# A change to a kernel

A Trainium2 kernel in raw Bass for eight cores. Each change is traced through the code before it is run; then its result is given, and at the end why.

## The inputs

From the reference program:

~~~python
kernel_name = 'mk_sandwich_d2_jaxref_r8_2bdd86'
~~~

The reference program's inputs, by name, type and shape, before any split over the cores:

~~~text
L0_attn_x: float32 [8, 512, 128]
L0_attn_Wq: float32 [128, 128]
L0_attn_gq: float32 [128]
L0_attn_bq: float32 [128]
L0_attn_Wk: float32 [128, 128]
L0_attn_gk: float32 [128]
L0_attn_bk: float32 [128]
L0_attn_Wv: float32 [128, 128]
L0_attn_gv: float32 [128]
L0_attn_bv: float32 [128]
L0_attn_Wp: float32 [128, 128]
L0_attn_bp: float32 [128]
L0_ffn_gate_w: float32 [16, 128]
L0_ffn_w1: float32 [16, 64, 128]
L0_ffn_w2: float32 [16, 128, 64]
L0_ffn_sfc1: float32 [256, 128]
L0_ffn_sfc2: float32 [256, 128]
L0_ffn_sfc3: float32 [128, 256]
L1_attn_W_Q: float32 [128, 128]
L1_attn_W_K: float32 [128, 128]
L1_attn_W_V: float32 [128, 128]
L1_attn_W_K_prime: float32 [128, 128]
L1_attn_W_O: float32 [128, 128]
L1_attn_alpha: float32 []
L1_ffn_wqkv: float32 [2, 128, 1536]
L1_ffn_q_scale: float32 [2, 64]
L1_ffn_k_scale: float32 [2, 64]
L1_ffn_wo: float32 [2, 512, 128]
L1_ffn_ln_g: float32 [2, 128]
L1_ffn_ln_b: float32 [2, 128]
L1_ffn_w1: float32 [2, 128, 682]
L1_ffn_b1: float32 [2, 682]
L1_ffn_w2: float32 [2, 341, 128]
L1_ffn_b2: float32 [2, 128]
~~~

## The kernel

This version passes the check below. Parts that the changes do not touch are left out, as marked.

~~~python
from contextlib import ExitStack
import numpy as np
import concourse.bass as bass
from concourse import mybir
ALU = mybir.AluOpType
ACT = mybir.ActivationFunctionType
AX = mybir.AxisListType
F32 = mybir.dt.float32
F32R = mybir.dt.float32r
BF16 = mybir.dt.bfloat16
U32 = mybir.dt.uint32
P = 128
B, N, D = 8, 512, 128
T = N // P
TILES = B * T
REST = TILES - T
CHUNKS = 4
CHUNK = REST // CHUNKS
EPS = 1e-5
NEG = -1e30
EXPERTS, HID_E, SHARED = 16, 64, 256
UNITS = SHARED // P + EXPERTS * HID_E // P
HEADS, HD = 16, 8
G = HEADS // 4
LAYERS, LH, LD = 2, 8, 64
INNER = LH * LD
PAIRS = LH // 2
BACK = 64
HID_F = 341
FF = [(0, 128), (128, 128), (256, HID_F - 256)]
def build(nc, x, wl0, gb, bp, gate, ew_a, ew_u, ew_d, wl1, alpha, wqkv, qks, wo, lngb, fw1, fb1, fw2, fb2,
          c_mat, c_sel, c_band, c_small, c_rot, out):
    ctx = ExitStack()
    with ctx:
        def sb(name, shape, dt=F32):
            return ctx.enter_context(nc.sbuf_tensor(name, shape, dt))
        def signal(name):
            return ctx.enter_context(nc.semaphore(name))
        ps = ctx.enter_context(nc.psum_tensor("ps", [P, 8, 512], F32))
        arena = ctx.enter_context(nc.sbuf_tensor("arena", [P, 8192], F32))
        arena2 = ctx.enter_context(nc.sbuf_tensor("arena2", [P, TILES * (D + 1)], F32))
        def part(start, *dims, arena=arena):
            names = "abcdef"[:len(dims)]
            size = int(np.prod(dims))
            flat = arena[:, start:start + size]
            if len(dims) == 1:
                return flat
            return flat.rearrange(f"p ({' '.join(names)}) -> p {' '.join(names)}", **dict(zip(names, dims)))
# ... lines 49 to 74 left out
        small = sb("small", [P, 81])
        half_neg = small[:, 0:16]
        iota = small[:, 16:32]
        one_at_hd, zero = small[:, 48:80], small[:, 80:81]
# ... lines 79 to 93 left out
        sig = part(2048, 3, N, arena=arena2)
        x_in = sb("x_in", [P, T, D])
        xa = sb("xa", [P, T, D])
        xb = sb("xb", [P, T, D])
        xc = xa
        o_rows = sb("o_rows", [P, T, D])
        xn = sb("xn", [P, T, D])
        xT = sb("xT", [P, N])
        hT = sb("hT", [P, N])
        y = x_in
        ln_st = sb("ln_st", [P, T, 6])
        ln_mv = sb("ln_mv", [P, T, 2])
        ln_ve = sb("ln_ve", [P, T])
        ln_rs = sb("ln_rs", [P, T])
        ln_nm = sb("ln_nm", [P, T])
        logit = sb("logit", [P, T, EXPERTS])
        top_v = sb("top_v", [P, T, 8])
        top_i = sb("top_i", [P, T, 8], U32)
        top_if = sb("top_if", [P, T, 2])
        top_d = sb("top_d", [P, T])
        top_w = sb("top_w", [P, 2, T])
        disp = sb("disp", [P, 4, T, EXPERTS])
        disp_p = sb("disp_p", [P, T, 3 * EXPERTS], BF16)
        disp_T = sb("disp_T", [3 * EXPERTS, N], BF16)
        act_h = sb("act_h", [P, 2, N])
        hid = sb("hid", [P, 2, N])
        cov = hid[:, 1, 0:D + 1]
        vv, vvw = hid[:, 0, 0:D], hid[:, 0, D:2 * D]
        rnd = sb("rnd", [P, 2, N], F32R)
        kz = sb("kz", [P, 2, 2, 4, N], F32R)
        q_max = sb("q_max", [P, 2, N], F32R)
# ... lines 125 to 132 left out
        o_nrm = sb("o_nrm", [P, 2, T * 4, HD])
        att = o_rows
        sq = part(0, 2, INNER)
        ssq = sb("ssq", [P, 2, LH])
# ... lines 137 to 144 left out
        v_loc = part(5120, T, INNER)
        rows_of = (y, o_rows, y)
        scratch = sb("scratch", [P, 1])
        half_st = sb("half_st", [P, 2, 2, 6])
# ... lines 149 to 181 left out
        s_var = signal("s_var")
        s_rstd = signal("s_rstd")
        s_rows = signal("s_rows")
# ... lines 185 to 188 left out
        a_var = signal("a_var")
        a_rstd = signal("a_rstd")
        a_rows = signal("a_rows")
# ... lines 192 to 262 left out
        FIRST_LOADS = [(mats[:], c_mat), (w0[:], wl0)]
        LOADS = {
# ... lines 265 to 272 left out
        FIRST_LOADED = 16 * len(FIRST_LOADS)
        LOADED = {use: 16 * len(loads) for use, loads in LOADS.items()}
        block = ctx.enter_context(nc.Block())
        STEPS = 2 * G
        STEP = 8
        EXP_AFTER = STEP + 4
        EXPS = STEP * STEPS
        BODIES = EXPS + EXP_AFTER + 5
        PROJECT_IN = {}
        for g in range(1, G):
            PROJECT_IN |= {16 * g - 13: 3 * g, 16 * g - 6: 3 * g + 1, 16 * g + 1: 3 * g + 2}
        ALL_SIX = -(-2 * (EXPS - EXP_AFTER) // 3) * 3
        def exp_bank(m):
            return m % 3 if m < ALL_SIX else (m - ALL_SIX) % 6
        KINDS = (1, 0, 2)
        def proj_bank(i):
            return i if i < 3 else 7
        ALL_PAIRS = T * PAIRS
        LAG = 2
        PROJECT = -2 * PAIRS + 2 - LAG
        TURN = PROJECT + 5
        OUTPUT = PAIRS + LAG + 1
        HALF_START = (2 * PAIRS + LAG + 2, 4 * PAIRS + LAG + 2)
        HALF_FF = (HALF_START[0] + 2, HALF_START[1] + 2)
        LEAD, LATE = 1 - PROJECT, -3
        LAST = HALF_FF[1] + 6
        LAYER_SLOTS = 29
        FIRST_PROBS = {max(0, PAIRS * t + TURN + 1 - LAG): t for t in range(T)}
        H2 = N // 2
        sum_bank, up_bank = (0, 7), (1, 3)
        def timetable():
            return [(l, s - l * LAYER_SLOTS) for s in range(-LEAD, (LAYERS - 1) * LAYER_SLOTS + LAST)
                    for l in range(LAYERS) if -LEAD <= s - l * LAYER_SLOTS < LAST]
        HALF_DONE = (HALF_FF[0] + 3, HALF_FF[1] + 4)
        def half_norm_no(l, h):
            return 5 + 2 * l + (h if l + 1 < LAYERS else 2 * h)
        def tile_in(n, first):
            t, r = divmod(n - first, PAIRS)
            return t if r == 0 and 0 <= t < T else None
        def wo_bank(t):
            return 1 if t < 2 else 7
        def turn_no(l, what, h):
            if what:
                return 5 + 4 * l + (2 if l + 1 < LAYERS else 1) * h
            return 3 + h if l == 0 else 2 + 4 * l + 2 * h
        def tiles_before(k):
            return T * (k - 1) if k <= 2 else 2 * T + 2 * (k - 3)
        def chunk_no(l, h, c):
            return 6 * l + 3 * h + c
        @block.sync
        def _(sp):
            def place_shifts(s):
                g, a = divmod(s, 2)
                sp.wait_ge(s_mT, s + 1)
                sp.wait_ge(s_qexp[a], 16 * (g + 1))
                sp.dma_start(q_exp[24 + a:P:32, a, :].bitcast(F32), mxT[:, a, :].bitcast(F32)).then_inc(s_shift[a], 16)
            def fill_keys(s):
                g, a = divmod(s, 2)
                sp.wait_ge(s_part, 3 * g + 1 + 2 * a)
                if g >= 2:
                    sp.wait_ge(s_exp, 2 * STEP * (s - 3))
                for j in range(4):
                    r = slice(32 * j, 32 * j + 32)
                    sp.dma_start(kz[r, g % 2, a, j, :].bitcast(F32), kk[r, a, :].bitcast(F32)).then_inc(s_fill[a], 16)
            def copy_queries(s):
                g, a = divmod(s, 2)
                if g >= 1:
                    sp.wait_ge(s_exp, 2 * STEP * (s - 1))
                sp.dma_start(q_exp[:, a, :].bitcast(F32), q_max[:, g % 2, :].bitcast(F32)).then_inc(s_qexp[a], 16)
            def store_out():
                for h in range(2):
                    half = slice(2 * h, 2 * h + 2)
                    sp.wait_ge(s_final, h + 1)
                    sp.dma_start(out_rows[:, half, :], xc[:, half, :]).then_inc(s_out, 16)
            sp.dma_start(x_in[:, :, :], x[:, 0:T, :]).then_inc(p_own, 16)
            for c in range(CHUNKS):
                r = slice(c * CHUNK, (c + 1) * CHUNK)
                sp.dma_start(x_rest[:, r, :], x[:, T + c * CHUNK:T + (c + 1) * CHUNK, :]).then_inc(p_rest[c], 16)
            for use, loads in LOADS.items():
                for dst, src in loads:
                    sp.dma_start(dst, src).then_inc(s_w[use], 16)
            fill_keys(0)
            for g in range(G):
# ... lines 356 to 365 left out
        def _(pool):
            pool.memset(xn_all[:, :, D:D + 1], 1.0).then_inc(p_one, 1)
            pool.wait_ge(s_small, 16)
            pool.wait_ge(p_var, 1)
            pool.tensor_tensor(ln_rs[:, :], ln_ve[:, :], half_neg[:, 0:T], ALU.pow).then_inc(p_rstd, 1)
            for c in range(CHUNKS):
                r = slice(c * CHUNK, (c + 1) * CHUNK)
                pool.wait_ge(p_var, c + 2)
                pool.tensor_tensor(r_rs[:, r], r_ve[:, r], half_neg[:, 0:CHUNK], ALU.pow)
                pool.drain()
                pool.tensor_tensor(r_nm[:, r], r_mv[:, r, 0], r_rs[:, r], ALU.mult)
                pool.drain()
                pool.tensor_scalar(r_nm[:, r], r_nm[:, r], -1.0, None, ALU.mult).then_inc(p_rstd, 1)
            pool.wait_ge(n_var, 1)
            pool.tensor_tensor(bn[:, 1, :], bn[:, 0, :], half_neg[:, 0:3], ALU.pow).then_inc(n_rstd, 1)
            pool.wait_ge(s_w["moe"], LOADED["moe"])
            pool.wait_ge(s_w0, FIRST_LOADED)
            pool.tensor_copy(ident_bf[:, :], ident)
            pool.tensor_copy(sel[:, :, :], sel_f[:, :, :]).then_inc(c_moe, 1)
            for k in range(1, 3):
                pool.wait_ge(a_var, k)
                pool.tensor_tensor(ln_rs[:, :], ln_ve[:, :], half_neg[:, 0:T], ALU.pow).then_inc(a_rstd, 1)
            pool.wait_ge(s_w["staged"], LOADED["staged"])
            pool.wait_ge(s_disp, 1)
            pool.memset(kz[:, :, :, :, :].bitcast(F32), 0.0)
            pool.memset(l_p[:, :, :], 0.0)
            pool.memset(waug[:, :, :, :, :, :], 0.0)
            pool.drain()
            pool.memset(hT[64:P, 0:1], 0.0)
            pool.drain().then_inc(s_zero, 1)
            for i in range(3):
                for r in range(3):
                    pool.tensor_copy(waug[:, i, :, :, r, :],
                                     w1_in[:, i, :].rearrange("p (g j d) -> p g j d", g=G, d=HD))
            pool.tensor_scalar(alpha_sb[:, 1:2], alpha_sb[:, 0:1], -1.0, 1.0, ALU.mult, ALU.add)
            pool.drain().then_inc(c_heads, 1)
            def rstd(k, m=T):
                pool.wait_ge(s_var, k)
                pool.tensor_tensor(ln_rs[:, 0:m], ln_ve[:, 0:m], half_neg[:, 0:m], ALU.pow).then_inc(s_rstd, 1)
            pool.tensor_tensor(v_aug[:, :, :, :].rearrange("p t h c -> p (t h) c"),
                               one_at_hd.unsqueeze(1).to_broadcast([P, T * HEADS, 32]),
                               zero.unsqueeze(2).to_broadcast([P, T * HEADS, 32]), ALU.add).then_inc(s_vone, 1)
            zero_b = zero.to_broadcast([P, LH // 2 * N])
            pool.tensor_tensor(q_bd[:, LH // 2:LH, :].rearrange("p h n -> p (h n)"), zero_b, zero_b, ALU.add)
            rstd(1)
            rstd(2)
            pool.tensor_copy(band[:, :, :], band_f[:, :, :])
            H = LD // 2
            for l in range(LAYERS):
                for i in range(2):
                    sc = qks_sb[:, l, i, :].unsqueeze(1).to_broadcast([P, T, LD])
                    pool.tensor_tensor(rot[:, l, 2 * i, :, :], rot_in[:, 2 * i, :, :], sc, ALU.mult)
                    for a in range(2):
                        pool.tensor_tensor(rot[:, l, 2 * i + 1, :, a * H:(a + 1) * H],
                                           rot_in[:, 2 * i + 1, :, a * H:(a + 1) * H],
                                           qks_sb[:, l, i, (1 - a) * H:(2 - a) * H].unsqueeze(1)
                                           .to_broadcast([P, T, H]), ALU.mult)
            pool.drain().then_inc(c_local, 1)
            pool.wait_ge(s_pv, 4 * STEPS)
            pool.tensor_tensor(q_bd[:, 0:LH // 2, :].rearrange("p h n -> p (h n)"), zero_b, zero_b, ALU.add)\
                .then_inc(s_qzero, 1)
            rstd(3)
            rstd(4)
            def inverse_norms(l, t, c):
                pool.wait_ge(l_ss, l * T + t + 1)
                pool.tensor_tensor(rn[:, t, c, :], ssq[:, c, :], half_neg[:, 0:LH], ALU.pow)\
                    .then_inc((l_rnq, l_rnk)[c], 1)
            def q_rows(l, t):
                i = l * T + t + 1
                pool.wait_ge(l_qprod, i)
                if i >= 2:
                    pool.wait_ge(l_qps, i - 1)
                pool.tensor_tensor(qk_rows[:, 0, :], rq[:, 0, :], rq[:, 1, :], ALU.add).then_inc(l_qrow, 1)
            def norm_probs(l, n):
                t, a = divmod(n, PAIRS)
                lo = P if t == 0 else BACK
                r = slice(2 * a, 2 * a + 2)
                pool.wait_ge(l_r, l * ALL_PAIRS + n + 1)
                pool.tensor_tensor(l_p[:, r, lo:2 * P], l_p[:, r, lo:2 * P],
                                   l_rec[:, r].unsqueeze(2).to_broadcast([P, 2, 2 * P - lo]), ALU.mult)\
                    .then_inc(l_pn, 1)
            for l, n in timetable():
# ... lines 448 to 458 left out
                if n in HALF_START:
                    rstd(half_norm_no(l, HALF_START.index(n)), 2)
                if l == LAYERS - 1 and n in HALF_DONE:
                    rstd(half_norm_no(l, HALF_DONE.index(n)) + 1, 2)
        @block.scalar
        def _(act):
            act.dma_start(small[:], c_small).then_inc(s_small, 16)
            for dst, src in FIRST_LOADS:
                act.dma_start(dst, src).then_inc(s_w0, 16)
            act.wait_ge(s_small, 16)
            act.activation(scratch[:, :], zero, ACT.Sigmoid)
# ... lines 470 to 486 left out
            act.copy(vvw[:, :], ps[:, 4, P:2 * P]).then_inc(s_vvw, 1)
            def columns(k, dst):
                act.wait_ge(s_turned, k)
                act.copy(dst, ps[:, 0, :]).then_inc(s_cols, 1)
            act.wait_ge(a_turned, 2)
            act.copy(xT[:, :], ps[:, 0, :]).then_inc(a_cols, 1)
# ... lines 493 to 504 left out
            def rounded(i):
                act.wait_ge(s_proj, i + 1)
                if i >= 2:
                    act.wait_ge(s_part, i - 1)
                act.activation(rnd[:, i % 2, :], ps[:, proj_bank(i), :], ACT.Identity,
                               bias=(0.0, k_one, kp_one)[KINDS[i % 3]]).then_inc(s_rnd, 1)
            def shifts(s):
                act.wait_ge(s_mps, s + 1)
                if s >= 2:
                    act.wait_ge(s_shift[s % 2], 16 * (s // 2))
                act.copy(mxT[:, s % 2, :], ps[0:4, 7, :]).then_inc(s_mT, 1)
            def exps(e):
                w, jp = divmod(e, 2)
                if jp == 0 and w >= 2:
                    act.wait_ge(s_pv, w - 1)
                for i in range(2):
                    m = 2 * e + i
                    act.wait_ge(s_sps, m + 1)
                    act.activation(prob[:, w % 2, 2 * jp + i, :], ps[:, exp_bank(m), :], ACT.Exp,
                                   scale=HD ** -0.5).then_inc(s_exp, 1)
# ... lines 525 to 548 left out
            def columns_late(l, h):
                act.wait_ge(s_turned, turn_no(l, 0, h))
                act.copy(hT[0:64, H2 * h:H2 * h + H2], ps[0:64, sum_bank[h], H2:N])
                w = H2 - h
                act.copy(hT[64:P, H2 * h + 1:H2 * h + 1 + w], ps[64:P, sum_bank[h], H2:H2 + w])\
                    .then_inc(s_cols, 1)
            def normed_columns(l, h):
                act.wait_ge(s_turned, turn_no(l, 1, h))
                act.activation(xT[:, H2 * h:H2 * h + H2], ps[:, sum_bank[h], 0:H2], ACT.Identity,
                               bias=lngb_sb[:, l, 1:2], scale=lngb_sb[:, l, 0:1]).then_inc(s_cols, 1)
            def gelu(l, h, c):
                i, m = chunk_no(l, h, c), FF[c][1]
                act.wait_ge(f_up, i + 1)
                if i >= 2:
                    act.wait_ge(f_hid, i - 1)
                act.activation(act_h[0:m, i % 2, 0:H2], ps[0:m, up_bank[h] + c % 2, 0:H2], ACT.Gelu,
                               bias=fb1_sb[0:m, l, 1, c:c + 1]).then_inc(f_act, 1)
            def squares(l, t):
                i = l * T + t + 1
                if i >= 2:
                    act.wait_ge(l_ss, i - 1)
                for j, c in enumerate((1, 0)):
                    act.wait_ge(l_qkv, 3 * (i - 1) + j + 1)
                    act.activation(sq[:, c, :], ps[:, c, :], ACT.Square).then_inc(l_sq, 1)
            def values(l, t):
                i = l * T + t + 1
                act.wait_ge(l_qkv, 3 * i)
                act.copy(v_loc[:, t, :], ps[:, 2, :]).then_inc(l_v, 1)
            def turned_k(l, t):
                act.wait_ge(l_kps, l * T + t + 1)
                act.copy(kT[:, :, t * P:(t + 1) * P], ps[:, 5, :].rearrange("p (a n) -> p a n", a=PAIRS))\
                    .then_inc(l_kT, 1)
            def turned_q(l, t):
                act.wait_ge(l_qps, l * T + t + 1)
                for e in range(2):
                    r = slice(64 * e, 64 * e + 64)
                    last = act.copy(q_bd[r, e:LH:2, t * P:(t + 1) * P],
                                    ps[r, 6, :].rearrange("p (a n) -> p a n", a=PAIRS))
                last.then_inc(l_qT, 1)
            def turned_probs(l, n):
                k = l * ALL_PAIRS + n + 1
                act.wait_ge(l_pps, k)
                if n >= 2:
                    act.wait_ge(l_pv, k - 2)
                act.copy(l_pT[:, n % 2, :, :, :].rearrange("p e k n -> p (e k n)"), ps[:, 5 + n % 2, :])\
                    .then_inc(l_pT_in, 1)
            def exps(l, n):
                t, a = divmod(n, PAIRS)
                k = l * ALL_PAIRS + n + 1
                lo = P if t == 0 else BACK
                act.wait_ge(l_max, k)
                if t >= 1:
# ... lines 601 to 607 left out
            def heads_out(l, t):
                act.wait_ge(l_pv, l * ALL_PAIRS + PAIRS * (t + 1))
                act.copy(l_oT[:, :, :].rearrange("p a n -> p (a n)"), ps[:, 7, :]).then_inc(l_o, 1)
# ... lines 611 to 644 left out
                if n == HALF_FF[1] + 3 and l + 1 < LAYERS:
                    act.activation(scratch[:, :], zero, ACT.Exp)
        @block.vector
        def _(dve):
            H = LD // 2
            def moments(src, var):
                for t in range(T):
                    dve.bn_stats(ln_st[:, t, :], src[:, t, :])
                dve.drain()
                for t in range(T):
                    dve.bn_aggr(ln_mv[:, t, :], ln_st[:, t, :])
                dve.drain()
                dve.tensor_scalar(ln_ve[:, :], ln_mv[:, :, 1], EPS, None, ALU.add).then_inc(var, 1)
            def normed(src, dst, rows=None):
                for t in range(T):
                    tile = dve.tensor_scalar(dst[:, t, :], src[:, t, :], ln_mv[:, t, 0:1], ln_rs[:, t:t + 1],
                                             ALU.subtract, ALU.mult)
                    if rows:
                        tile.then_inc(rows, 1)
                dve.drain()
            def residual(src, x_old, shifted, x_new, var):
                for t in range(T):
                    dve.scalar_tensor_tensor(shifted[:, t, :], src[:, t, :], ln_rs[:, t:t + 1], x_old[:, t, :],
                                             ALU.mult, ALU.add)
                dve.tensor_tensor(ln_nm[:, :], ln_mv[:, :, 0], ln_rs[:, :], ALU.mult)
                dve.drain()
                moments(shifted, var)
                for t in range(T):
                    dve.tensor_scalar(x_new[:, t, :], shifted[:, t, :], ln_nm[:, t:t + 1], None, ALU.subtract)
            dve.wait_ge(p_own, 16)
            moments(x_in, p_var)
            def rest_stats(c):
                r = slice(c * CHUNK, (c + 1) * CHUNK)
                dve.wait_ge(p_rest[c], 16)
                for t in range(c * CHUNK, (c + 1) * CHUNK):
                    dve.bn_stats(r_st[:, t, :], x_rest[:, t, :])
                dve.drain()
                for t in range(c * CHUNK, (c + 1) * CHUNK):
                    dve.bn_aggr(r_mv[:, t, :], r_st[:, t, :])
                dve.drain()
                dve.tensor_scalar(r_ve[:, r], r_mv[:, r, 1], EPS, None, ALU.add).then_inc(p_var, 1)
            dve.wait_ge(p_rstd, 1)
            for t in range(T):
                dve.tensor_scalar(xn_all[:, t, 0:D], x_in[:, t, :], ln_mv[:, t, 0:1], ln_rs[:, t:t + 1],
                                  ALU.subtract, ALU.mult).then_inc(p_rows, 1)
            for c in range(CHUNKS):
                rest_stats(c)
            dve.wait_ge(p_rstd, CHUNKS + 1)
            for t in range((CHUNKS - 1) * CHUNK, REST):
                dve.tensor_scalar(xn_all[:, T + t, 0:D], x_rest[:, t, :], r_rs[:, t:t + 1], r_nm[:, t:t + 1],
                                  ALU.mult, ALU.add).then_inc(p_last, 1)
            dve.wait_ge(s_w["norm"], LOADED["norm"])
            dve.tensor_scalar(bn[:, 4, :], gb_sb[:, 1:6:2], 4.0, -4.0, ALU.mult, ALU.add)
            dve.wait_ge(p_wcov, 1)
            dve.tensor_tensor(wcov[:, :, :], ps[:, 5, 0:3 * D].rearrange("p (i d) -> p i d", i=3), w0[:, 0:3, :],
                              ALU.mult).then_inc(p_prod, 1)
            dve.tensor_copy(h_mean[:, :], ps[:, 6, 0:3])
            dve.drain()
            dve.tensor_tensor(h_sq[:, :], h_mean[:, :], h_mean[:, :], ALU.mult)
            dve.drain()
            dve.wait_ge(p_diag, 1)
            dve.tensor_tensor(bn[:, 0, :], ps[:, 7, 0:3], h_sq[:, :], ALU.subtract)
            dve.drain()
            dve.tensor_scalar(bn[:, 0, :], bn[:, 0, :], 0.0, EPS, ALU.max, ALU.add).then_inc(n_var, 1)
            dve.wait_ge(n_rstd, 1)
            dve.scalar_tensor_tensor(bn[:, 2, :], bn[:, 1, :], 4.0, gb_sb[:, 0:6:2], ALU.mult, ALU.mult)
            dve.drain()
            dve.tensor_tensor(bn[:, 0, :], bn[:, 2, :], h_mean[:, :], ALU.mult)
            dve.drain()
            dve.tensor_tensor(bn[:, 3, :], bn[:, 4, :], bn[:, 0, :], ALU.subtract).then_inc(n_aff, 1)
            dve.wait_ge(s_vvps, 1)
            dve.tensor_tensor(vv[:, :], ps[:, 4, 0:P], blocks, ALU.mult).then_inc(s_vv, 1)
            dve.wait_ge(s_sig, 3)
            dve.tensor_tensor(sig[:, 0, :], sig[:, 0, :], sig[:, 1, :], ALU.mult).then_inc(s_qk, 1)
            dve.wait_ge(s_oput, 1)
            dve.tensor_tensor(xb[:, :, :], ps[:, 3, :].rearrange("p (t d) -> p t d", t=T),
                              bp_sb[:, :].unsqueeze(1).to_broadcast([P, T, D]), ALU.add)
            dve.drain()
            moments(xb, a_var)
            dve.wait_ge(a_rstd, 1)
            residual(xb, x_in, xb, xa, a_var)
            dve.wait_ge(a_rstd, 2)
            normed(xb, xn, a_rows)
            def rows_ready(tiles):
                dve.drain().then_inc(s_rows, tiles)
            def residual_norm(k, src, x_old, x_new, dst):
                moments(src, s_var)
                dve.wait_ge(s_rstd, k)
                residual(src, x_old, o_rows, x_new, s_var)
                dve.wait_ge(s_rstd, k + 1)
                normed(o_rows, dst, s_rows)
            dve.wait_ge(s_logit, 1)
            dve.tensor_copy(logit[:, :, :], ps[:, 6, 0:T * EXPERTS].rearrange("p (t e) -> p t e", t=T))
            dve.drain()
            for t in range(T):
                dve.max(top_v[:, t, :], logit[:, t, :])
            dve.drain()
            dve.tensor_tensor(top_d[:, :], top_v[:, :, 1], top_v[:, :, 0], ALU.subtract).then_inc(s_top, 1)
            for t in range(T):
                dve.max_index(top_i[:, t, :], top_v[:, t, :], logit[:, t, :])
            dve.drain()
            dve.tensor_copy(top_if[:, :, :], top_i[:, :, 0:2])
            dve.drain()
            iota_b = iota.unsqueeze(1).to_broadcast([P, T, EXPERTS])
            for i in range(2):
                dve.tensor_tensor(disp[:, i, :, :], iota_b,
# ... lines 751 to 753 left out
            for i in range(2):
                dve.tensor_tensor(disp[:, 2 + i, :, :], disp[:, i, :, :],
                                  top_w[:, i, :].unsqueeze(2).to_broadcast([P, T, EXPERTS]), ALU.mult)
            dve.drain()
            dve.tensor_tensor(disp[:, 0, :, :], disp[:, 2, :, :], disp[:, 3, :, :], ALU.add)
            dve.drain()
            E = EXPERTS
            dve.tensor_copy(disp_p[:, :, 0:E], disp[:, 0, :, :])
            dve.drain()
            dve.tensor_tensor(disp[:, 1, :, :], disp[:, 0, :, :], disp_p[:, :, 0:E], ALU.subtract)
            dve.drain()
            dve.tensor_copy(disp_p[:, :, E:2 * E], disp[:, 1, :, :])
            dve.drain()
            dve.tensor_tensor(disp_p[:, :, 2 * E:3 * E], disp[:, 1, :, :], disp_p[:, :, E:2 * E], ALU.subtract)\
                .then_inc(s_disp, 1)
            for n in range(UNITS):
                dve.wait_ge(s_silu, n + 1)
                if n >= 2:
                    dve.wait_ge(s_down, n - 1)
                dve.tensor_tensor(hid[:, n % 2, :], ps[:, 3 + n % 2, :], act_h[:, n % 2, :], ALU.mult)\
                    .then_inc(s_hid, 1)
            dve.wait_ge(s_down, UNITS)
            residual_norm(1, ps[:, 7, :].rearrange("p (t d) -> p t d", t=T), xa, xb, xn)
            def parts(i):
                g, kind = i // 3, KINDS[i % 3]
                dve.wait_ge(s_rnd, i + 1)
                if kind == 0 and g >= 2:
                    for a in range(2):
                        dve.wait_ge(s_qexp[a], 16 * (g - 1))
                if kind and g >= 1:
                    dve.wait_ge(s_fill[kind - 1], 64 * g)
                dst = q_max[:, g % 2, :] if kind == 0 else kk[:, kind - 1, :]
                dve.scalar_tensor_tensor(dst, rnd[:, i % 2, :], (q_low, k_low, kp_low)[kind],
                                         ps[:, proj_bank(i), :], ALU.mult, ALU.add).then_inc(s_part, 1)
            def maxima(n):
                s, qt, j = n // 16, n // 4 % 4, n % 4
                if s >= 2 and n % 16 == 0:
                    dve.wait_ge(s_mps, s - 1)
                dve.wait_ge(s_aps, n + 1)
                dve.tensor_reduce(mx[:, s % 2, qt, j:j + 1], ps[:, 3 + n % 3, :], AX.X, ALU.max,
                                  negate=True).then_inc(s_amax, 1)
            def output(s):
                g, a = divmod(s, 2)
                dve.wait_ge(s_ops, s + 1)
                o = ps[:, 7, :].rearrange("p (u c) -> p u c", c=32)
                dve.reciprocal(rec[:, :], o[:, :, HD])
                dve.drain()
                dve.scalar_tensor_tensor(o_nrm[:, a, :, :], o[:, :, 0:HD], alpha_sb[:, a:a + 1],
                                         rec[:, :].unsqueeze(2).to_broadcast([P, T * 4, HD]), ALU.mult, ALU.mult)\
                    .then_inc(s_onrm, 1)
                dve.drain()
                if a == 1:
                    first, second = (o_nrm[:, i, :, :].rearrange("p (t j) d -> p t (j d)", t=T) for i in range(2))
                    dve.tensor_tensor(att[:, :, 32 * g:32 * g + 32], first, second, ALU.add)
            dve.wait_ge(c_heads, 1)
            for i in range(3):
                parts(i)
            for k in range(BODIES):
                s, r = k // STEP - 1, k % STEP
                if k < EXPS:
                    maxima(2 * k)
                    maxima(2 * k + 1)
                if k - 1 in PROJECT_IN:
                    parts(PROJECT_IN[k - 1])
                if r == 7 and s >= 1:
                    output(s - 1)
            rows_ready(T)
            dve.wait_ge(s_lout, 1)
            residual_norm(3, ps[:, 1, :].rearrange("p (t d) -> p t d", t=T), xb, xc, y)
            def half_moments(l, h):
                dve.wait_ge(l_shps, 2 * l + h + 1)
                for i in range(2):
                    dve.bn_stats(half_st[:, i, 0, :], rows_of[l][:, 2 * h + i, 0:64])
                    dve.bn_stats(half_st[:, i, 1, :], ps[:, up_bank[h], 64 * i:64 * i + 64])
                dve.drain()
                for i in range(2):
                    dve.bn_aggr(ln_mv[:, i, :], half_st[:, i, :, :].rearrange("p a s -> p (a s)"))
                dve.drain()
                dve.tensor_scalar(ln_ve[:, 0:2], ln_mv[:, 0:2, 1], EPS, None, ALU.add).then_inc(s_var, 1)
            def half_normed(l, h):
                dve.wait_ge(s_rstd, half_norm_no(l, h))
                for i in range(2):
                    for dst, src in ((xn[:, 2 * h + i, 0:64], rows_of[l][:, 2 * h + i, 0:64]),
                                     (xn[:, 2 * h + i, 64:P], ps[:, up_bank[h], 64 * i:64 * i + 64])):
                        last = dve.tensor_scalar(dst, src, ln_mv[:, i, 0:1], ln_rs[:, i:i + 1],
                                                 ALU.subtract, ALU.mult)
                    last.then_inc(s_rows, 1)
                dve.drain()
            def hidden(l, h, c):
                i, m = chunk_no(l, h, c), FF[c][1]
                dve.wait_ge(f_act, i + 1)
                if i >= 2:
                    dve.wait_ge(f_down, i - 1)
                dve.scalar_tensor_tensor(hid[0:m, i % 2, 0:H2], ps[0:m, up_bank[h] + c % 2, H2:N],
                                         fb1_sb[0:m, l, 0, c:c + 1], act_h[0:m, i % 2, 0:H2],
                                         ALU.add, ALU.mult).then_inc(f_hid, 1)
            def ff_rows(l, h):
                src, dst = (v[:, 2 * h:2 * h + 2, :] for v in (rows_of[l], rows_of[l + 1]))
                dve.tensor_tensor(dst, src, fb2_sb[:, l, :].unsqueeze(1).to_broadcast([P, 2, D]), ALU.add)
                dve.drain()
                dve.wait_ge(f_down, chunk_no(l, h, 2) + 1)
                dve.tensor_tensor(dst, dst, ps[:, sum_bank[h], 0:H2].rearrange("p (t d) -> p t d", t=2), ALU.add)
                if l + 1 < LAYERS:
                    rows_ready(2)
                else:
                    dve.drain()
            def sums(l, t):
                i = l * T + t + 1
                dve.wait_ge(l_sq, 2 * i)
                if i >= 2:
                    dve.wait_ge(l_rnq, i - 1)
                dve.tensor_reduce(ssq[:, :, :], sq[:, :, :].rearrange("p i (h d) -> p i h d", d=LD), AX.X, ALU.add)
                dve.drain()
                dve.tensor_scalar(ssq[:, :, :], ssq[:, :, :], 1e-24, None, ALU.max).then_inc(l_ss, 1)
            def rotated(l, t, c):
                i = l * T + t + 1
                dve.wait_ge(l_sq, 2 * i - c)
                if i >= 2:
                    dve.wait_ge((l_qrow, l_krow)[c], i - 1)
                pa, pb = (rq[:, i, :].rearrange("p (h d) -> p h d", d=LD) for i in range(2)) if c == 0 else (ra, rb)
                src = ps[:, c, :].rearrange("p (h d) -> p h d", d=LD)
                cos = rot[:, l, 2 * c, t, :].unsqueeze(1).to_broadcast([P, LH, LD])
                dve.tensor_tensor(pa, src, cos, ALU.mult)
                for a in range(2):
                    sin = rot[:, l, 2 * c + 1, t, a * H:(a + 1) * H].unsqueeze(1).to_broadcast([P, LH, H])
                    last = dve.tensor_tensor(pb[:, :, a * H:(a + 1) * H], src[:, :, (1 - a) * H:(2 - a) * H], sin,
                                             ALU.mult)
                if c == 0:
                    last.then_inc(l_qprod, 1)
                else:
                    dve.drain()
                    dve.tensor_tensor(ra[:, :, :], ra[:, :, :], rb[:, :, :], ALU.add).then_inc(l_kread, 1)
            def scaled_k(l, t):
                i = l * T + t + 1
                dve.wait_ge(l_rnk, i)
                if i >= 2:
                    dve.wait_ge(l_kps, i - 1)
                dve.tensor_tensor(qk_rows[:, 1, :].rearrange("p (h d) -> p h d", d=LD), ra[:, :, :],
                                  rn[:, t, 1, :].unsqueeze(2).to_broadcast([P, LH, LD]), ALU.mult)\
                    .then_inc(l_krow, 1)
            def local_max(l, n):
                t, a = divmod(n, PAIRS)
                r = slice(2 * a, 2 * a + 2)
                if a == 0:
                    dve.wait_ge(l_rnq, l * T + t + 1)
                    dve.tensor_scalar(l_sc[:, t % 2, :], rn[:, t, 0, :], 8.0, None, ALU.mult)
                dve.wait_ge(l_s, l * ALL_PAIRS + n + 1)
                s2 = ps[:, 3 + a % 2, 0:2 * (BACK + P)].rearrange("p (e c) -> p e c", e=2)
                dve.tensor_reduce(l_mx[:, r], s2[:, :, BACK if t == 0 else 0:], AX.X, ALU.max, negate=True)
                dve.drain()
                dve.tensor_tensor(l_nb[:, r], l_mx[:, r], l_sc[:, t % 2, r], ALU.mult).then_inc(l_max, 1)
            def reciprocals(l, n):
                r = slice(2 * (n % PAIRS), 2 * (n % PAIRS) + 2)
                dve.wait_ge(l_exp, l * ALL_PAIRS + n + 1)
                dve.reciprocal(l_rec[:, r], l_sum[:, r]).then_inc(l_r, 1)
            def last_moments(h):
                for i in range(2):
                    dve.bn_stats(ln_st[:, i, :], y[:, 2 * h + i, :])
                dve.drain()
                for i in range(2):
                    dve.bn_aggr(ln_mv[:, i, :], ln_st[:, i, :])
                dve.drain()
                dve.tensor_scalar(ln_ve[:, 0:2], ln_mv[:, 0:2, 1], EPS, None, ALU.add).then_inc(s_var, 1)
            def last_added(h):
                half = slice(2 * h, 2 * h + 2)
                dve.wait_ge(s_rstd, half_norm_no(LAYERS - 1, h) + 1)
                for i in range(2):
                    dve.tensor_scalar(xn[:, 2 * h + i, :], y[:, 2 * h + i, :], ln_mv[:, i, 0:1],
                                      ln_rs[:, i:i + 1], ALU.subtract, ALU.mult)
                dve.drain()
                dve.tensor_tensor(xc[:, half, :], xc[:, half, :], xn[:, half, :], ALU.add).then_inc(s_final, 1)
            def output_added(l, t):
                dve.wait_ge(l_wo, l * T + t + 1)
                dve.tensor_tensor(rows_of[l][:, t, :], rows_of[l][:, t, :], ps[:, wo_bank(t), 0:D], ALU.add)\
                    .then_inc(l_res, 1)
# ... lines 929 to 969 left out
        def _(pe):
            def turn(src, dst, rows=None, count=0):
                for t in range(T):
                    if rows:
                        pe.wait_ge(rows, count + (t + 1))
                    last = pe.transpose(dst[:, t * P:(t + 1) * P], src[:, t, :], ident)
                return last
            pe.wait_ge(s_w0, FIRST_LOADED)
            pe.wait_ge(p_one, 1)
            def gram(i):
                last = pe.matmul(ps[:, 4, 0:D + 1], xn_all[:, i, 0:D], xn_all[:, i, :],
                                 start=(i == 0), stop=(i == TILES - 1))
                return last
# ... lines 983 to 1019 left out
            last.then_inc(s_oput, 1)
            def turn_rows(k, src):
                turn(src, ps[:, 0, :], s_rows, tiles_before(k)).then_inc(s_turned, 1)
            turn(xn, ps[:, 0, :], a_rows).then_inc(a_turned, 1)
            pe.wait_ge(a_cols, 2)
            pe.wait_ge(s_w["moe"], LOADED["moe"])
# ... lines 1026 to 1030 left out
            def down(n):
                pe.wait_ge(s_hid, n + 1)
                for t in range(T):
                    last = pe.matmul(ps[:, 7, t * P:(t + 1) * P], hid[:, n % 2, t * P:(t + 1) * P], wd_sb[:, n, :],
                                     start=(n == 0 and t == 0), stop=(n == UNITS - 1), skip_group_check=True)
                last.then_inc(s_down, 1)
# ... lines 1037 to 1060 left out
            def project_heads(i):
                g, kind = i // 3, KINDS[i % 3]
                pe.matmul(ps[:, proj_bank(i), :], waug[:, kind, g, :, :, :].rearrange("p j r d -> p (j r d)"),
                          xT[:, :], start=True, stop=True).then_inc(s_proj, 1)
            def scores_for_maxima(n):
                s, qt, j = n // 16, n // 4 % 4, n % 4
                g, a = divmod(s, 2)
                if n % 16 == 0:
                    pe.wait_ge(s_part, 3 * g + 2)
                    pe.wait_ge(s_fill[a], 64 * (g + 1))
                if n >= 3:
                    pe.wait_ge(s_amax, n - 2)
                pe.matmul(ps[:, 3 + n % 3, :], q_max[:, g % 2, qt * P:(qt + 1) * P], kz[:, g % 2, a, j, :],
                          start=True, stop=True).then_inc(s_aps, 1)
            def turn_maxima(s):
                pe.wait_ge(s_amax, 16 * (s + 1))
                for qt in range(T):
                    last = pe.transpose(ps[0:4, 7, qt * P:(qt + 1) * P], mx[:, s % 2, qt, :], ident)
                last.then_inc(s_mps, 1)
            def scores_for_exps(m):
                w, j = divmod(m, 4)
                s, kt = divmod(w, 4)
                g, a = divmod(s, 2)
                if m % 16 == 0:
                    pe.wait_ge(s_shift[a], 16 * (g + 1))
                if 3 <= m < ALL_SIX + 3:
                    pe.wait_ge(s_exp, m - 2)
                elif m >= ALL_SIX + 6:
                    pe.wait_ge(s_exp, m - 5)
                pe.matmul(ps[:, exp_bank(m), :], kz[:, g % 2, a, j, kt * P:(kt + 1) * P], q_exp[:, a, :],
                          start=True, stop=True).then_inc(s_sps, 1)
            def weigh(w):
                s, kt = divmod(w, 4)
                pe.wait_ge(s_exp, 4 * w + 4)
                if kt == 0 and s >= 1:
                    pe.wait_ge(s_oT, s)
                for j in range(4):
                    last = pe.matmul(ps[32 * j:32 * j + 32, 6, :], v_aug[:, kt, 4 * (s // 2) + j, :],
                                     prob[:, w % 2, j, :], start=(kt == 0), stop=(kt == T - 1))
                last.then_inc(s_pv, 1)
            def turn_output(s):
                pe.wait_ge(s_oT, s + 1)
                for t in range(T):
                    last = pe.transpose(ps[:, 7, t * P:(t + 1) * P], oT[:, t * P:(t + 1) * P], ident)
                last.then_inc(s_ops, 1)
# ... lines 1106 to 1139 left out
            def turn_half(l, what, h):
                k = turn_no(l, what, h)
                src = (rows_of[l], xn)[what]
                for i in range(2):
                    pe.wait_ge(s_rows, tiles_before(k) + i + 1)
                    o = H2 * (1 - what) + P * i
                    last = pe.transpose(ps[:, sum_bank[h], o:o + P], src[:, 2 * h + i, :], ident)
                last.then_inc(s_turned, 1)
            def project(l, t, c):
                i = l * T + t + 1
                if i >= 2:
                    pe.wait_ge((l_qprod, l_kread, l_v)[c], i - 1)
                pe.matmul(ps[:, c, :], hT[:, t * P:(t + 1) * P], wqkv_sb[:, l, c, :],
                          start=True, stop=True).then_inc(l_qkv, 1)
            def turn_q_or_k(l, t, c):
                i = l * T + t + 1
                rows, turned = ((l_qrow, l_qps), (l_krow, l_kps))[c]
                pe.wait_ge(rows, i)
                before = PAIRS * t + TURN + 1 - LAG
                if c == 0 and before >= 1:
                    pe.wait_ge(l_pT_in, l * ALL_PAIRS + before)
                for a in range(PAIRS):
                    last = pe.transpose(ps[:, 6 - c, a * P:(a + 1) * P], qk_rows[:, c, a * P:(a + 1) * P], ident)
                last.then_inc(turned, 1)
# ... lines 1164 to 1195 left out
            def local_weigh(l, n):
                t, a = divmod(n, PAIRS)
                pe.wait_ge(l_pT_in, l * ALL_PAIRS + n + 1)
                if a == 0 and t >= 1:
                    pe.wait_ge(l_o if wo_bank(t - 1) != 7 else l_res, l * T + t)
                for e in range(2):
                    h = 2 * a + e
# ... lines 1203 to 1208 left out
            def output_rows(l, t):
                pe.wait_ge(l_o, l * T + t + 1)
                if t == 0:
                    pe.wait_ge(l_kread, l * T + T)
                elif wo_bank(t) == wo_bank(t - 1):
                    pe.wait_ge(l_res, l * T + t)
                for a in range(PAIRS):
                    last = pe.matmul(ps[:, wo_bank(t), 0:D], l_oT[:, a, :], wo_sb[:, l, a, :],
                                     start=(a == 0), stop=(a == PAIRS - 1))
                last.then_inc(l_wo, 1)
            def shift_upper(l, h):
                pe.wait_ge(l_res, l * T + 2 * h + 2)
                up, v = up_bank[h], rows_of[l]
                pe.matmul(ps[:, up, 0:P].rearrange("p (t d) -> p t d", t=2), shift, v[:, 2 * h:2 * h + 2, 64:P],
                          start=True, stop=False)
                if h == 0:
                    last = pe.matmul(ps[:, up, 64:P], carry, v[:, 0, 64:P], start=False, stop=True)
                else:
                    last = pe.matmul(ps[:, up, 0:P].rearrange("p (t d) -> p t d", t=2), carry, v[:, 1:3, 64:P],
                                     start=False, stop=True)
                last.then_inc(l_shps, 1)
            def ff_up(l, h, c):
                o, m = FF[c]
                if c == 0:
                    pe.wait_ge(s_cols, turn_no(l, 1, h))
                if c >= 2:
                    pe.wait_ge(f_hid, chunk_no(l, h, c) - 1)
                for a in range(2):
                    w = (1 - a) * HID_F + o
                    last = pe.matmul(ps[0:m, up_bank[h] + c % 2, H2 * a:H2 * a + H2], fw1_sb[:, l, w:w + m],
                                     xT[:, H2 * h:H2 * h + H2], start=True, stop=True)
                last.then_inc(f_up, 1)
            def ff_down(l, h, c):
                i, m = chunk_no(l, h, c), FF[c][1]
                pe.wait_ge(f_hid, i + 1)
                for t in range(2):
                    last = pe.matmul(ps[:, sum_bank[h], t * P:(t + 1) * P], hid[0:m, i % 2, t * P:(t + 1) * P],
                                     fw2_sb[0:m, l, c, :], start=(c == 0 and t == 0), stop=(c == 2),
                                     skip_group_check=True)
                last.then_inc(f_down, 1)
# ... lines 1249 to 1331 left out
def kernel(**inputs):
# ... lines 1333 to 1336 left out
    def cat(parts, axis=1):
        return np.concatenate(parts, axis=axis)
    def rows(v, shape):
        return np.broadcast_to(v, shape)
    fb1 = np.zeros((LAYERS, 2, 3 * P), np.float32)
# ... lines 1342 to 1373 left out
    args = [nc.dram_tensor(k, a.shape, mybir.dt.from_np(a.dtype), kind="ExternalInput").ap()
            for k, a in cores[0].items()]
    args.append(nc.dram_tensor("out", (N, D), F32, kind="ExternalOutput").ap())
# ... lines 1377 to 1380 left out
~~~

## The check

Each version is built for the chip and then run in the instruction-level simulator with its race detector on. The run must end, and the outputs must be finite and agree with the reference within bounds. A version can fail by a data race, a semaphore race, a deadlock, NaN or inf, wrong values, a read of memory that it has not written, or a refusal by the build. The simulator fills memory that was never written with NaN and refuses most reads of bytes that still belong to an earlier tile.

## Change 1, to the kernel above

~~~diff
--- before.py
+++ after.py
@@ -106,6 +106,9 @@
         ln_ve = sb("ln_ve", [P, T])
         ln_rs = sb("ln_rs", [P, T])
         ln_nm = sb("ln_nm", [P, T])
+        x_mu = sb("x_mu", [P, T])
+        x_vk = sb("x_vk", [P, T])
+        ln_cov = sb("ln_cov", [P, T])
         logit = sb("logit", [P, T, EXPERTS])
         top_v = sb("top_v", [P, T, 8])
         top_i = sb("top_i", [P, T, 8], U32)
@@ -662,17 +665,38 @@
                     if rows:
                         tile.then_inc(rows, 1)
                 dve.drain()
-            def residual(src, x_old, shifted, x_new, var):
+            def residual_norm(k, src, x_old, shifted, x_new, dst, var, rstd, rows):
+                moments(src, var)
+                for t in range(T):
+                    dve.scalar_tensor_tensor(shifted[:, t, :], src[:, t, :], ln_mv[:, t, 0:1], x_old[:, t, :],
+                                             ALU.subtract, ALU.mult, accum_out=ln_cov[:, t:t + 1])
+                dve.drain()
+                dve.tensor_scalar(ln_cov[:, :], ln_cov[:, :], 2.0 / D, None, ALU.mult)
+                dve.drain()
+                dve.wait_ge(rstd, k)
+                dve.scalar_tensor_tensor(ln_ve[:, :], ln_rs[:, :], -EPS, ln_cov[:, :], ALU.mult, ALU.add)
+                dve.drain()
+                dve.tensor_tensor(ln_ve[:, :], ln_ve[:, :], ln_rs[:, :], ALU.mult)
+                dve.drain()
+                dve.tensor_tensor(ln_ve[:, :], ln_ve[:, :], x_vk[:, :], ALU.add).then_inc(var, 1)
                 for t in range(T):
                     dve.scalar_tensor_tensor(shifted[:, t, :], src[:, t, :], ln_rs[:, t:t + 1], x_old[:, t, :],
                                              ALU.mult, ALU.add)
                 dve.tensor_tensor(ln_nm[:, :], ln_mv[:, :, 0], ln_rs[:, :], ALU.mult)
                 dve.drain()
-                moments(shifted, var)
+                dve.tensor_tensor(ln_mv[:, :, 0], ln_nm[:, :], x_mu[:, :], ALU.add)
+                dve.drain()
+                dve.wait_ge(rstd, k + 1)
+                normed(shifted, dst, rows)
                 for t in range(T):
                     dve.tensor_scalar(x_new[:, t, :], shifted[:, t, :], ln_nm[:, t:t + 1], None, ALU.subtract)
+                dve.tensor_scalar(x_vk[:, :], ln_ve[:, :], 1.0, None, ALU.add)
+                dve.drain()
             dve.wait_ge(p_own, 16)
             moments(x_in, p_var)
+            dve.drain()
+            dve.tensor_scalar(x_vk[:, :], ln_ve[:, :], 1.0, None, ALU.add)
+            dve.tensor_copy(x_mu[:, :], ln_mv[:, :, 0])
             def rest_stats(c):
                 r = slice(c * CHUNK, (c + 1) * CHUNK)
                 dve.wait_ge(p_rest[c], 16)
@@ -720,19 +744,9 @@
             dve.tensor_tensor(xb[:, :, :], ps[:, 3, :].rearrange("p (t d) -> p t d", t=T),
                               bp_sb[:, :].unsqueeze(1).to_broadcast([P, T, D]), ALU.add)
             dve.drain()
-            moments(xb, a_var)
-            dve.wait_ge(a_rstd, 1)
-            residual(xb, x_in, xb, xa, a_var)
-            dve.wait_ge(a_rstd, 2)
-            normed(xb, xn, a_rows)
+            residual_norm(1, xb, x_in, o_rows, xa, xn, a_var, a_rstd, a_rows)
             def rows_ready(tiles):
                 dve.drain().then_inc(s_rows, tiles)
-            def residual_norm(k, src, x_old, x_new, dst):
-                moments(src, s_var)
-                dve.wait_ge(s_rstd, k)
-                residual(src, x_old, o_rows, x_new, s_var)
-                dve.wait_ge(s_rstd, k + 1)
-                normed(o_rows, dst, s_rows)
             dve.wait_ge(s_logit, 1)
             dve.tensor_copy(logit[:, :, :], ps[:, 6, 0:T * EXPERTS].rearrange("p (t e) -> p t e", t=T))
             dve.drain()
@@ -773,7 +787,7 @@
                 dve.tensor_tensor(hid[:, n % 2, :], ps[:, 3 + n % 2, :], act_h[:, n % 2, :], ALU.mult)\
                     .then_inc(s_hid, 1)
             dve.wait_ge(s_down, UNITS)
-            residual_norm(1, ps[:, 7, :].rearrange("p (t d) -> p t d", t=T), xa, xb, xn)
+            residual_norm(1, ps[:, 7, :].rearrange("p (t d) -> p t d", t=T), xa, o_rows, xb, xn, s_var, s_rstd, s_rows)
             def parts(i):
                 g, kind = i // 3, KINDS[i % 3]
                 dve.wait_ge(s_rnd, i + 1)
@@ -819,7 +833,7 @@
                     output(s - 1)
             rows_ready(T)
             dve.wait_ge(s_lout, 1)
-            residual_norm(3, ps[:, 1, :].rearrange("p (t d) -> p t d", t=T), xb, xc, y)
+            residual_norm(3, ps[:, 1, :].rearrange("p (t d) -> p t d", t=T), xb, o_rows, xc, y, s_var, s_rstd, s_rows)
             def half_moments(l, h):
                 dve.wait_ge(l_shps, 2 * l + h + 1)
                 for i in range(2):
~~~

### Trace

1. The diff hunk by hunk.
- Hunk 1: three new SBUF tensors `x_mu`, `x_vk`, `ln_cov`, each [P, 4] F32, 16 bytes per partition.
- Hunk 2: `residual` becomes `residual_norm(k, src, x_old, shifted, x_new, dst, var, rstd, rows)`. The second `moments` is replaced by algebra on `ln_cov`, `ln_ve`, `x_vk`, `x_mu`; `normed` moves ahead of the `x_new` loop; `x_vk` is refreshed at the end. After `moments(x_in, p_var)` there is a drain, then seeds for `x_vk` and `x_mu`.
- Hunk 3: the first use is `residual_norm(1, xb, x_in, o_rows, xa, xn, a_var, a_rstd, a_rows)`; the old wrapper goes.
- Hunks 4 and 5: the calls for PSUM bank 7 (k=1) and bank 1 (k=3) pass `o_rows`, `s_var`, `s_rstd`, `s_rows`.
No Pool line is in the diff.

2. Is the algebra right? The new row is shifted = src·rs + x_old. Its variance is var(src)·rs² + 2·rs·cov + var(x_old). With rs = (var(src)+EPS)^-1/2, the first term is 1 − EPS·rs². The code forms `ln_rs * -EPS + ln_cov`, multiplies by `ln_rs`, and adds `x_vk`. The seed is `x_vk = ln_ve + 1.0` = var(x_old)+EPS+1. The sum is var(shifted)+EPS, the quantity that Pool raises to a power. `ln_cov` is sum((src−mu)·x_old)·2/D, and subtracting mu makes centring x_old unnecessary. The formula is correct, provided `accum_out` sums along the row; the Trainium skill does not say which operation this instruction's accumulator applies.

3. Do `x_mu` and `x_vk` stay valid across the three calls? x_new = shifted − `ln_nm`, with `ln_nm` = mean(src)·rs, so mean(x_new) = mean(x_old) and `x_mu` never changes. Its variance equals var(shifted), and the closing `tensor_scalar(x_vk, ln_ve, 1.0, None, ALU.add)` restores the form. The chain of x_old is x_in, xa, xb, and each was the previous call's x_new. The seeds are written by Vector right after `moments(x_in, p_var)` and a drain, before `rest_stats` or any later `moments` touches `ln_ve`. Pool reads `ln_ve` at the same time under `p_var`, and two reads do not conflict.

4. Semaphore counts. Each call raises `var` once inside `moments` and once at the new `ln_ve` add, so twice, as before. For `a_var` Pool runs `for k in range(1, 3)`; for `s_var`, `rstd(1)` to `rstd(4)` match the calls with k=1 and k=3. `rows` is raised T=4 times by `normed`. The totals agree, so no wait is left short.

5. `ln_ve` reuse. `moments` writes `ln_ve` and raises `var` to 1. Pool reads it and writes `ln_rs`, raising `rstd` to 1. Vector overwrites `ln_ve` only after `dve.wait_ge(rstd, k)`, so the Pool read has ended. This write is ordered.

6. `ln_rs` reuse is the matching question in the other direction: when may Pool write the second inverse deviation over the first? Pool's code for the first call is `pool.wait_ge(a_var, k)` followed by `pool.tensor_tensor(ln_rs[:, :], ln_ve[:, :], half_neg[:, 0:T], ALU.pow).then_inc(a_rstd, 1)`, for k = 1 and 2. There is a single buffer `ln_rs`, 4 columns.

The Vector order in the call with k=1 is:
- `moments(xb, a_var)`: `a_var` = 1; Pool writes `ln_rs`, `a_rstd` = 1.
- `dve.wait_ge(rstd, 1)` passes; three instructions build `ln_ve`, the last with `.then_inc(var, 1)`: `a_var` = 2.
- Only then `for t in range(T)`: `scalar_tensor_tensor(shifted[:, t, :], src[:, t, :], ln_rs[:, t:t + 1], x_old...)`, t = 0, 1, 2, 3.
- Then `dve.tensor_tensor(ln_nm, ln_mv[:, :, 0], ln_rs, ALU.mult)`.
- Only later `dve.wait_ge(rstd, 2)`.

At `a_var` = 2 Pool's wait for k=2 is met and it writes all four columns of `ln_rs`. Vector's reads at t = 0 to 3 and the `ln_nm` product need the first value and come after the increment that releases Pool. Nothing makes Pool wait for them: its only wait is on `a_var`, and Vector's next wait comes after the reads. The Trainium skill's architecture overview says that engines run in parallel and synchronize only through semaphores, so neither queue orders this pair.

7. Could a line of the removed code have supplied that order? It did: in the old `residual` the `ln_rs` reads and `ln_nm` came first, then `dve.drain()`, and then `moments(shifted, var)` raised `var`. The second increment therefore followed every read of the old `ln_rs`. The new derivation raises it ahead of those reads. The overlap is plain: Pool has one 4-column instruction, while Vector still has four 128-column instructions and a product to run.

8. The other calls repeat it. With k=1 on `s_var`, Pool's `rstd(1)` and `rstd(2)` are consecutive and each waits only on `s_var`; the second write meets Vector's reads of `ln_rs`. For k=3, `rstd(3)` and `rstd(4)` do likewise. The fault is first met in the `a_var` call.

9. Remaining places. The `shifted` buffer `o_rows` first receives the covariance products, then the real rows; drains lie between them, and both writes are on Vector. `ln_mv[:, :, 0]` is overwritten after a drain that follows its last use in `ln_nm`, and `normed` reads it after another drain. In the third call `normed` writes `y` (x_in) while x_old is xb and x_new is xa, so no bytes are shared. Moving the `x_new` loop behind the `rows` increments leaves xa, xb and xc to later Vector reads and to `store_out`, which waits on `s_final`. Every read of PSUM banks 7 and 1 through `src` comes before `normed` raises `s_rows`.

10. Operand rules. `scalar_tensor_tensor` takes at most one PSUM tensor (`src`), with its scalar from SBUF at partition 0, which fits the Trainium skill's PSUM rule of one PSUM tensor input. The new tensors add 48 bytes of payload per partition; the full total cannot be formed from the printed lines.

11. Weighing: the formulas and counts hold, but the second increment of `var` lets Pool overwrite `ln_rs` while Vector still has five reads of the old value ahead. No printed wait closes it, and it occurs on the first call. Stale or mixed scales would also give wrong numbers, but the unordered access is met first. The forecast is a data race on `ln_rs` between Pool and Vector.

Verdict before the run: it fails with a data race (chance of passing: 4 in 100).

### Result

The version failed with a data race.

~~~text
RaceCondition: Single-core race (core 0)
WRITE(ln_rs) without proper synchronization with prior op READ(ln_rs) which is DVE instruction #112, but this WRITE is only synchronized with DVE instructions through #111.
Prior Instruction I-1365 : DVE TensorScalarPtr out=[dt.float32@o_rows_set:[[512, 128], [1, 128]]] in=[dt.float32@xb_set:[[512, 128], [1, 128]], dt.float32@ln_rs_set:[[4, 128], [1, 1]], dt.float32@x_in_set:[[512, 128], [1, 128]]] op0=AluOpType.mult reverse0=False op1=AluOpType.add reverse1=False apply_transpose=False is_tensor_scalar_addr=False is_scalar_tensor_tensor=True is_tensor_tensor_scan=False negate_second_output=False 
Current Instruction I-203 :  PL TensorTensor wait:S[a_var]>=2 out=[dt.float32@ln_rs_set:[[4, 128], [1, 4]]] in=[dt.float32@ln_ve_set:[[4, 128], [1, 4]], dt.float32@small_set:[[81, 128], [1, 4]]] op=AluOpType.pow  update:S[a_rstd]++1
~~~

## Trying a fix

Steps 6 and 7 found this fault. DVE #112 is the first `shifted` row's read of `ln_rs`, and #111 is the `ln_ve` add that raises `a_var` to 2. Pool's I-203 needs only that count. The second increment must follow the five reads. Moving it in the shared helper also mends the `s_var` calls of step 8.

~~~diff
--- before.py
+++ after.py
@@ -679,10 +679,10 @@
                 dve.tensor_tensor(ln_ve[:, :], ln_ve[:, :], ln_rs[:, :], ALU.mult)
                 dve.drain()
-                dve.tensor_tensor(ln_ve[:, :], ln_ve[:, :], x_vk[:, :], ALU.add).then_inc(var, 1)
+                dve.tensor_tensor(ln_ve[:, :], ln_ve[:, :], x_vk[:, :], ALU.add)
                 for t in range(T):
                     dve.scalar_tensor_tensor(shifted[:, t, :], src[:, t, :], ln_rs[:, t:t + 1], x_old[:, t, :],
                                              ALU.mult, ALU.add)
                 dve.tensor_tensor(ln_nm[:, :], ln_mv[:, :, 0], ln_rs[:, :], ALU.mult)
-                dve.drain()
+                dve.drain().then_inc(var, 1)
                 dve.tensor_tensor(ln_mv[:, :, 0], ln_nm[:, :], x_mu[:, :], ALU.add)
                 dve.drain()
~~~

The drain completes the four row reads and the `ln_nm` product before it releases Pool, and it also completes the `ln_ve` write that Pool reads. Each call still raises `var` twice, and no buffer is added. Vector waits for `rstd` to reach k + 1 only after this increment, and its wait for k is met by Pool's answer to the increment in `moments`, so no cycle arises. The remaining risk is numerical: `accum_out` must form a row sum, and the variance from algebra must stay within the bounds. The ordering looks complete, so passing is likely. Chance of passing: 87 in 100.

The patched version passed the check.

The pass confirms that two increments of `var` per call still suffice, and that the variance by algebra agrees with the reference within the bounds; the patched version was not run on a chip. The patch cures the fault. It gives up the overlap of Pool's second power with the `shifted` rows and the `ln_nm` product. A second buffer for Pool's second result, read by `normed`, would be another place to mend.

## Why change 1 failed

The deciding rule comes from the code and the message: an increment covers only the reads before it. Before the change, the reads of `ln_rs` in `residual` and a drain stood ahead of `moments(shifted, var)`, whose last instruction raised the second count.

A chip would be exposed too: the overview page says engines run in parallel unless a semaphore stands between them, so the first inverse deviation could be replaced before Vector uses it.

The trace in hindsight. The forecast was right. Steps 6 and 7 decided it. The five reads (four rows and `ln_nm`) recount correctly, as do the 48 new bytes.

Step 3 has two slips. It says "before `rest_stats` or any later `moments` touches `ln_ve`", but `rest_stats` writes `r_ve`, not `ln_ve`. It also says that each `x_old` "was the previous call's x_new"; that holds for `xa` and `xb`, while `x_in` is the loaded input. The conclusion stands, since the seeds are computed from `x_in`.

The patched version keeps the covariance algebra and `accum_out`, so step 2's doubt about the accumulated sum and step 10's open space total are settled for the build and the simulator. The later calls in step 8 follow from the code; the failing run stopped at the first.

To carry over. When a change moves a semaphore increment earlier, list the reads and writes of each buffer that the released engine will overwrite, and the writes that it will read. Check that each still precedes the increment or is ordered by another wait; totals that agree do not show it.
